# A change to a kernel

A Trainium2 kernel in raw Bass. Each change is traced through the code before it is run; then its result is given, and at the end why.

## The inputs

From the reference program:

~~~python
kernel_name = 'mk_prb_d1_jaxref_r8_7519e2'
~~~

The reference program's inputs, by name, type and shape:

~~~text
L0_attn_x: float32 [4, 1024, 128]
L0_attn_rby: float32 [3]
L0_attn_Wq: float32 [128, 128]
L0_attn_bq: float32 [128]
L0_attn_Wk: float32 [128, 128]
L0_attn_bk: float32 [128]
L0_attn_Wv: float32 [128, 128]
L0_attn_bv: float32 [128]
L0_attn_Wo: float32 [128, 128]
L0_attn_bo: float32 [128]
L0_attn_ln_gamma: float32 [128]
L0_attn_ln_beta: float32 [128]
L0_ffn_gate_w: float32 [128, 8]
L0_ffn_gate_b: float32 [8]
L0_ffn_w1: float32 [8, 128, 512]
L0_ffn_b1: float32 [8, 512]
L0_ffn_w2: float32 [8, 512, 128]
L0_ffn_b2: float32 [8, 128]
~~~

## The kernel

This version passes the check below. Parts that the changes do not touch are left out, as marked.

~~~python
from contextlib import ExitStack
import concourse.bass as bass
from concourse import mybir
F32 = mybir.dt.float32
BF16 = mybir.dt.bfloat16
F32R = mybir.dt.float32r
ALU = mybir.AluOpType
ACT = mybir.ActivationFunctionType
AX_X = mybir.AxisListType.X
P = 128
B, S, D = 4, 1024, 128
H, DK = 16, 8
NT = S // P
E, F = 8, 512
FT = F // P
CH = 512
NC = S // CH
U = 4
NG = H // U
NU = B * NG
NW = NU * NC
PARTS = 3
PROD = PARTS * PARTS * DK
KR = 96
KR2 = KR + PARTS
RING = 4
HALF = 2 * S
ITEMS = 16
LEAD = 3
PI = 3.14159265358979
PI_DOWN = 3.1415925
TILES = E * FT
CHUNKS = B * NC
LAG = 2
PARTS_STORES = PARTS * NG * 16
TAIL_STEPS = 16
TENSION = abs(1.0 - 1.0)
PHASE = 0.1
EPS_ADAPTIVE = 0.1 * 1.2246467991473532e-16
ROUND = 1.5 * 2.0 ** 23
TWO_PI_HI = 6.28125
TWO_PI_LO = 6.283185307179586 - 6.28125
class Chain:
    def __init__(self, eng, sem):
        self.eng, self.sem, self.n, self.base, self.outer = eng, sem, 0, 0, []
    def done(self, ins):
        ins.then_inc(self.sem, 1)
        self.n += 1
    def settle(self):
        self.eng.wait_ge(self.sem, self.base + self.n)
    def link(self, ins):
        self.done(ins)
        self.settle()
    def turn(self, i, per_turn):
        self.outer.append((self.base, self.n, per_turn))
        self.base = self.base + i * per_turn
    def end_turns(self, turns):
        self.base, start, per_turn = self.outer.pop()
        assert self.n - start == per_turn, (self.n - start, per_turn)
        self.n = start + turns * per_turn
def row(vec, n=P):
    return vec.partition_broadcast(n)
def build(nc, x, rby, wqT, bq, wkT, bk, wvT, bv, woT, bo, gamma, beta, gate_w, gate_b, w1, b1T, w2, b2T,
          ident_in, freq, pos, rank_in, out):
    with ExitStack() as whole:
        def sb(ctx, name, shape, dt=F32):
            return ctx.enter_context(nc.sbuf_tensor(name, shape, dt))
        def sem(name):
            return whole.enter_context(nc.semaphore(name))
        qk_parts = nc.dram_tensor("qk_parts", (2, NU, PARTS, DK, U, S), BF16, kind="Internal").ap()
        mask_rows = nc.dram_tensor("mask_rows", (B, E, S), BF16, kind="Internal").ap()
        xp_rows = nc.dram_tensor("xp_rows", (B, S, D), F32, kind="Internal").ap()
        attn_sums = nc.dram_tensor("attn_sums", (2, B, P, S), F32, kind="Internal").ap()
        bank = whole.enter_context(nc.psum_tensor("bank", [P, 8, CH], F32))
        X = sb(whole, "X", [P, B * NT, D])
        V = sb(whole, "V", [P, B * NT, D])
        ident = sb(whole, "ident", [P, P])
        wo = sb(whole, "wo", [P, D])
        bo_row = sb(whole, "bo_row", [P, D])
        gam_row = sb(whole, "gam_row", [P, D])
        beta_row = sb(whole, "beta_row", [P, D])
        coef = sb(whole, "coef", [P, 16])
        RED, BLUE, YELLOW, QSCALE, LN_EPS, OUT_FACTOR, DEN2, ROOT, TMP, GAM = (coef[:, i:i + 1] for i in range(10))
        vectors_in = sem("vectors_in")
        weights_in = sem("weights_in")
        experts_in = sem("experts_in")
        x_in = [sem(f"x_in{b}") for b in range(B)]
        setup_done = sem("setup_done")
        q_scaled = sem("q_scaled")
        pe_ready = sem("pe_ready")
        centred = sem("centred")
        root_ready = sem("root_ready")
        var_ready = sem("var_ready")
        std_ready = sem("std_ready")
        angle_ready = sem("angle_ready")
        sine_ready = sem("sine_ready")
        dve_chain = sem("dve_chain")
        act_chain = sem("act_chain")
        pool_chain = sem("pool_chain")
        xn_ready = sem("xn_ready")
        xp_ready = sem("xp_ready")
        xn_turned = sem("xn_turned")
        xp_turned = sem("xp_turned")
        xnT_ready = sem("xnT_ready")
        xpT_ready = sem("xpT_ready")
        gate_ready = sem("gate_ready")
        q_ready = sem("q_ready")
        k_ready = sem("k_ready")
        v_ready = sem("v_ready")
        xn_split = sem("xn_split")
        xp_stored = sem("xp_stored")
        q_read = sem("q_read")
        k_read = sem("k_read")
        v_read = sem("v_read")
        q_rest = sem("q_rest")
        k_rest = sem("k_rest")
        q_second = sem("q_second")
        k_second = sem("k_second")
        q_parts = sem("q_parts")
        k_parts = sem("k_parts")
        q_stored = sem("q_stored")
        k_stored = sem("k_stored")
        mask_ready = sem("mask_ready")
        mask_turned = sem("mask_turned")
        maskT_ready = sem("maskT_ready")
        mask_stored = sem("mask_stored")
        mask_spread = sem("mask_spread")
        prob_in = sem("prob_in")
        prob_exp = sem("prob_exp")
        high_ready = sem("high_ready")
        low_ready = sem("low_ready")
        hid_ready = sem("hid_ready")
        hid_relu = sem("hid_relu")
        hid_split = sem("hid_split")
        hid_used = sem("hid_used")
        sum_read = sem("sum_read")
        acc_ready = sem("acc_ready")
        acc_turned = sem("acc_turned")
        base_ready = sem("base_ready")
        beta_added = sem("beta_added")
        late_in = sem("late_in")
        ones_set = sem("ones_set")
        blank_ready = sem("blank_ready")
        pads_first = sem("pads_first")
        pads_rest = sem("pads_rest")
        unit_in = sem("unit_in")
        item_ready = sem("item_ready")
        item_read = sem("item_read")
        max_ready = sem("max_ready")
        max_turned = sem("max_turned")
        maxT_ready = sem("maxT_ready")
        maxT_parts = sem("maxT_parts")
        max_in = sem("max_in")
        logits_ready = sem("logits_ready")
        exp_out = sem("exp_out")
        v_staged = sem("v_staged")
        av_done = sem("av_done")
        sums_out = sem("sums_out")
        sums_stored = sem("sums_stored")
        sums_in = sem("sums_in")
        outT_ready = sem("outT_ready")
        proj_ready = sem("proj_ready")
        xpb_ready = sem("xpb_ready")
        y_ready = sem("y_ready")
        row_var = sem("row_var")
        row_std = sem("row_std")
        row_scale = sem("row_scale")
        row_norm = sem("row_norm")
        gam_done = sem("gam_done")
        result_ready = sem("result_ready")
        tail_chain = sem("tail_chain")
        result_out = sem("result_out")
        tail_in = [sem(f"tail_in{b}") for b in range(B)]
        tail_xp = [sem(f"tail_xp{b}") for b in range(B)]
        def two_banks(i):
            return bank[:, i:i + 2, :].rearrange("p c s -> p (c s)")
        with ExitStack() as experts:
            W1H = sb(experts, "W1H", [P, E, F], F32R)
            W2H = sb(experts, "W2H", [P, E, F], F32R)
            W1L = sb(experts, "W1L", [P, E, F], F32R)
            W2L = sb(experts, "W2L", [P, E, F], F32R)
            B1 = sb(experts, "B1", [P, E, FT])
            B2 = sb(experts, "B2", [P, E])
            XTH = sb(experts, "XTH", [P, B * S], F32R)
            XTL = sb(experts, "XTL", [P, B * S], F32R)
            with ExitStack() as one:
                wq, wk, wv = (sb(one, n, [P, D]) for n in ("wq", "wk", "wv"))
                gw = sb(one, "gw", [P, E])
                gb_row = sb(one, "gb_row", [P, E])
                bv_row = sb(one, "bv_row", [P, D])
                bqk = sb(one, "bqk", [P, 2])
                rden = sb(one, "rden", [P, D // 2])
                posc = sb(one, "posc", [P, NT])
                ang = sb(one, "ang", [P, NT, D // 2])
                turns_ = sb(one, "turns_", [P, NT, D // 2])
                pe_ = sb(one, "pe_", [P, NT, D])
                bn = sb(one, "bn", [P, B * NT, 6])
                mean_var = sb(one, "mean_var", [P, B * NT, 2])
                stat = sb(one, "stat", [P, 3, B * NT])
                var, std, rstd = (stat[:, i, :] for i in range(3))
                xc = sb(one, "xc", [P, NT, D])
                xs = sb(one, "xs", [P, NT, D])
                xnT = sb(one, "xnT", [P, S])
                xpT = sb(one, "xpT", [P, S])
                q32 = sb(one, "q32", [P, S])
                k32 = sb(one, "k32", [P, S])
                parts = sb(one, "parts", [P, 2, PARTS, S], BF16)
                gate = sb(one, "gate", [P, 8, NT, E])
                few = sb(one, "few", [P, 8, NT])
                order = sb(one, "order", [P, E])
                mask = sb(one, "mask", [P, NT, E])
                maskT = sb(one, "maskT", [E, S], BF16)
                raw = sb(one, "raw", [P, 2, E // B, F])
                half_sin = turns_
                def tiles(t, b):
                    return t[:, bass.ds(b * NT, NT), :]
                def spread(t):
                    return t.unsqueeze(2).to_broadcast([P, NT, E])
                ranks = order[:].unsqueeze(1).to_broadcast([P, NT, E])
                with nc.Block() as block:
                    @block.sync
                    def _(sp):
# ... lines 223 to 229 left out
                        def move(b, first=False):
                            if not first:
                                sp.wait_ge(low_ready, 2 * b)
                            pair = bass.ds(b * (E // B), E // B)
# ... lines 234 to 260 left out
                    def _(act):
# ... lines 262 to 273 left out
                        def front(b, first=False):
                            if not first:
                                act.wait_ge(gate_ready, b)
                                act.wait_ge(xn_split, b)
# ... lines 278 to 284 left out
                            act.wait_ge(q_scaled, 1)
                            if not first:
                                act.wait_ge(q_parts, b)
                                act.wait_ge(q_stored, b * PARTS_STORES)
# ... lines 289 to 291 left out
                            nc.scalar.activation(parts[:, 0, 0, :], two_banks(4), ACT.Identity, bias=bqk[:, 0:1],
                                                 scale=QSCALE).then_inc(q_read, 1)
                            if not first:
                                act.wait_ge(k_parts, b)
                                act.wait_ge(k_stored, b * PARTS_STORES)
# ... lines 297 to 303 left out
                            nc.scalar.copy(parts[:, 1, 1, :], k32[:]).then_inc(k_second, 1)
                            if not first:
                                act.wait_ge(mask_stored, b * 16)
                            act.wait_ge(mask_turned, b + 1)
                            nc.scalar.copy(maskT[:], bank[0:E, 6:8, :].rearrange("p c s -> p (c s)")).then_inc(maskT_ready, 1)
                            if not first:
                                act.wait_ge(low_ready, 2 * b)
                            act.wait_ge(experts_in, b * (3 * 16) + 3 * 16)
# ... lines 312 to 318 left out
                    def _(dve):
# ... lines 320 to 368 left out
                        def normalise(b, first=False):
                            if not first:
                                dve.wait_ge(xn_turned, b)
                                dve.wait_ge(xp_ready, b)
                            at = bass.ds(b * NT, NT)
                            v.tensor_tensor(xc[:], tiles(X, b), mean_var[:, at, 0:1].to_broadcast([P, NT, D]),
                                            ALU.subtract).then_inc(centred, 1)
                            dve.wait_ge(centred, b + 1)
                            v.tensor_tensor(xc[:], xc[:], stat[:, 2, at].unsqueeze(2).to_broadcast([P, NT, D]),
                                            ALU.mult).then_inc(xn_ready, 1)
                        GATE_STEPS = 16
# ... lines 380 to 415 left out
                        with dve.Fori(0, B - 1) as b:
                            ch.turn(b, GATE_STEPS)
                            front(b)
                            ch.end_turns(B - 1)
                        front(B - 1, ahead=False)
                    @block.gpsimd
                    def _(pool):
                        tt = nc.gpsimd.tensor_tensor
                        def encode(b, first=False):
                            pool.wait_ge(xn_ready, b + 1)
                            if not first:
                                pool.wait_ge(xp_turned, b)
                                pool.wait_ge(xp_stored, b * 16)
                            tt(xs[:], xc[:], pe_[:], ALU.add).then_inc(xp_ready, 1)
# ... lines 430 to 448 left out
                    def _(pe):
                        mm, turned = nc.tensor.matmul, nc.tensor.transpose
                        pe.wait_ge(weights_in, 5 * 16)
                        def front(b, first=False):
                            if not first:
                                pe.wait_ge(k_read, 2 * b)
                            pe.wait_ge(xn_ready, b + 1)
                            for t in range(NT):
                                last = turned(bank[:, t // 4, (t % 4) * P:(t % 4 + 1) * P], xc[:, t, :], ident[:])
                            last.then_inc(xn_turned, 1)
                            if not first:
                                pe.wait_ge(v_read, b)
                            pe.wait_ge(xp_ready, b + 1)
                            for t in range(NT):
                                last = turned(bank[:, 2 + t // 4, (t % 4) * P:(t % 4 + 1) * P], xs[:, t, :], ident[:])
                            last.then_inc(xp_turned, 1)
                            if not first:
                                pe.wait_ge(maskT_ready, b)
                            pe.wait_ge(xnT_ready, 2 * b + 2)
# ... lines 468 to 488 left out
            HIDDEN = (0, 1, 6, 7)
            CREDIT_SPLIT, CREDIT_USED, CREDIT_RELU, CREDIT_SUM, CREDIT_BASE = 2, 4, 8, 2, 1
            with ExitStack() as one:
                mask_all = sb(one, "mask_all", [P, 2, E, CH], BF16)
                hid = sb(one, "hid", [P, 2, CH])
                HH = sb(one, "HH", [P, FT, CH], F32R)
                HL = sb(one, "HL", [P, FT, CH], F32R)
                masked = sb(one, "masked", [P, 2, CH])
                acc = sb(one, "acc", [P, CH])
                with nc.Block() as block:
                    @block.sync
                    def _(sp):
                        def load_mask(c):
                            b, half = c >> 1, c & 1
                            if not isinstance(c, int):
                                b = b & (B - 1)
                                sp.compute_val(b)
                                sp.compute_val(half)
                                sp.wait_ge(mask_spread, c * 16)
                                sp.wait_ge(sum_read, (c - 1) * E + CREDIT_SUM)
                            elif c:
                                sp.wait_ge(mask_spread, c * 16)
                            sp.dma_start(mask_all[:, bass.ds(half, 1)].rearrange("p o e s -> p (o e) s"),
# ... lines 512 to 519 left out
                    def _(act):
                        with act.Fori(0, CHUNKS) as c:
                            for j in range(TILES):
                                e, t, n = j // FT, j % FT, c * TILES + j
                                act.wait_ge(hid_ready, n + 1)
                                act.wait_ge(hid_split, n - 1 + CREDIT_SPLIT)
                                act.wait_ge(hid_used, n - 3 + CREDIT_USED)
                                nc.scalar.activation(hid[:, j % 2, :], bank[:, HIDDEN[t], :], ACT.Relu,
                                                     bias=B1[:, e, t:t + 1]).then_inc(hid_relu, 1)
                                nc.scalar.activation(HH[:, t, :], bank[:, HIDDEN[t], :], ACT.Relu,
                                                     bias=B1[:, e, t:t + 1]).then_inc(hid_relu, 1)
                    @block.vector
                    def _(dve):
# ... lines 533 to 538 left out
                        def split(c, j):
                            n = c * TILES + j
                            dve.wait_ge(hid_relu, 2 * n + 2 + CREDIT_RELU)
                            v.tensor_tensor(HL[:, j % FT, :], hid[:, j % 2, :], HH[:, j % FT, :].bitcast(F32),
                                            ALU.subtract).then_inc(hid_split, 1)
                        def take(c, e, first=False):
                            n = c * E + e
                            dve.wait_ge(hid_used, n * FT + FT + CREDIT_USED)
                            if e == 0:
                                dve.wait_ge(mask_spread, c * 16 + 16)
                                if not first:
                                    dve.wait_ge(acc_turned, c)
                            dst = acc[:] if e == 0 else masked[:, e % 2, :]
                            v.scalar_tensor_tensor(dst, bank[:, 2 + e % 2, :], B2[:, e:e + 1],
                                                   mask_all[:, bass.ds(c & 1, 1), e, :].rearrange("p o s -> p (o s)"),
                                                   ALU.add, ALU.mult).then_inc(sum_read, 1)
                        def add(c, e):
                            dve.wait_ge(sum_read, c * E + e + 1 + CREDIT_SUM)
                            if e > 1:
                                dve.wait_ge(acc_ready, c * (E - 1) + e - 1)
                            v.tensor_tensor(acc[:], acc[:], masked[:, e % 2, :], ALU.add).then_inc(acc_ready, 1)
                        def give(c):
                            dve.wait_ge(acc_turned, c + 1)
                            xt = X[:, bass.ds(c * (NT // NC), NT // NC), :]
                            v.tensor_tensor(xt, xt, bank[:, 5, :].rearrange("p (t d) -> p t d", d=D),
                                            ALU.add).then_inc(base_ready, 1)
                        def chunk(c, first=False):
                            for j in range(TILES):
                                e = j // FT
                                split(c, j)
                                if j % FT == 2 and e:
                                    take(c, e - 1, first)
                                if j % FT == 3 and e > 1:
                                    add(c, e - 1)
                                if not first and j == 2:
                                    take(c - 1, E - 1)
                                if not first and j == 3:
                                    add(c - 1, E - 1)
                                if not first and j == 7:
                                    give(c - 1)
                        dve.wait_ge(beta_added, B)
                        chunk(0, first=True)
                        with dve.Fori(1, CHUNKS) as c:
                            chunk(c)
                        take(CHUNKS - 1, E - 1)
                        add(CHUNKS - 1, E - 1)
                        give(CHUNKS - 1)
                    @block.gpsimd
                    def _(pool):
                        for b in range(B):
                            xt = X[:, b * NT:(b + 1) * NT, :]
                            nc.gpsimd.tensor_tensor(xt, xt, beta_row[:].unsqueeze(1).to_broadcast([P, NT, D]),
                                                    ALU.add).then_inc(beta_added, 1)
                    @block.tensor
                    def _(pe):
                        mm, turned = nc.tensor.matmul, nc.tensor.transpose
                        def first_weights(c, j):
                            e, t, n = j // FT, j % FT, c * TILES + j
                            pe.wait_ge(hid_relu, 2 * (n - 3) + CREDIT_RELU)
                            dst, cols, at = bank[:, HIDDEN[t], :], slice(t * P, (t + 1) * P), bass.ds(c * CH, CH)
                            mm(dst, W1H[:, e, cols], XTH[:, at], start=True, stop=False)
                            mm(dst, W1H[:, e, cols], XTL[:, at], start=False, stop=False)
                            mm(dst, W1L[:, e, cols], XTH[:, at], start=False, stop=True).then_inc(hid_ready, 1)
                        def second_weights(c, j):
                            e, t = j // FT, j % FT
                            if t == 0:
                                pe.wait_ge(sum_read, c * E + e - 1 + CREDIT_SUM)
                            pe.wait_ge(hid_split, c * TILES + j + 1 + CREDIT_SPLIT)
                            dst, cols = bank[:, 2 + e % 2, :], slice(t * P, (t + 1) * P)
                            mm(dst, W2H[:, e, cols], HH[:, t, :], start=(t == 0), stop=False)
                            mm(dst, W2H[:, e, cols], HL[:, t, :], start=False, stop=False)
                            last = mm(dst, W2L[:, e, cols], HH[:, t, :], start=False, stop=(t == FT - 1))
                            last.then_inc(hid_used, 1)
                        def turn(c):
                            pe.wait_ge(acc_ready, c * (E - 1) + E - 1)
                            pe.wait_ge(base_ready, c + CREDIT_BASE)
                            for t in range(NT // NC):
                                last = turned(bank[:, 5, t * P:(t + 1) * P], acc[:, t * P:(t + 1) * P], ident[:])
                            last.then_inc(acc_turned, 1)
                        def chunk(c, first=False):
                            for j in range(TILES):
                                first_weights(c, j)
                                if j >= LAG:
                                    second_weights(c, j - LAG)
                                elif not first:
                                    second_weights(c - 1, TILES + j - LAG)
                                if j == 5 and not first:
                                    turn(c - 1)
                        chunk(0, first=True)
                        with pe.Fori(1, CHUNKS) as c:
                            chunk(c)
                        second_weights(CHUNKS - 1, TILES - 2)
                        second_weights(CHUNKS - 1, TILES - 1)
                        turn(CHUNKS - 1)
        STEPS = NT
        WIDE = (4, 5, 0, 1)
        CREDIT_AV, CREDIT_EXP, CREDIT_ITEM, CREDIT_PAIR = STEPS, 2, 2, 1
        CREDIT_MAX, CREDIT_SUMS = PARTS * 16, 2 * U * 16
        UC = U * S
        LOADS = 2 * PARTS
        CREDIT_UNIT = LOADS * 16
        with ExitStack() as two:
            QS = sb(two, "QS", [KR2, RING * UC], BF16)
            KS = sb(two, "KS", [KR2, RING * UC], BF16)
            probs = sb(two, "probs", [P, 2, U, CH])
            VS = sb(two, "VS", [P, STEPS, U, 32])
            row_max = sb(two, "row_max", [P, ITEMS])
            neg_max = sb(two, "neg_max", [P, ITEMS])
            maxT = sb(two, "maxT", [ITEMS, P])
            zeros = sb(two, "zeros", [ITEMS, P])
            max_rest = sb(two, "max_rest", [ITEMS, P])
            max_parts = sb(two, "max_parts", [ITEMS, PARTS, P], BF16)
            sums = sb(two, "sums", [P, 2, CH])
            blank = sb(two, "blank", [KR - PROD, S], BF16)
            one_row = sb(two, "one_row", [PARTS, S], BF16)
            with nc.Block() as block:
                @block.sync
                def _(sp):
                    def ahead(*values):
                        for value in values:
                            if not isinstance(value, int):
                                sp.compute_val(value)
                    def load_unit(u):
                        slot = u & (RING - 1)
                        ahead(slot)
                        cols = bass.ds(slot * UC, UC)
                        sp.wait_ge(unit_in, u * (LOADS * 16) + CREDIT_UNIT)
                        for i in range(PARTS):
                            rows = slice(i * PARTS * DK, (i + 1) * PARTS * DK)
                            sp.dma_start(KS[rows, cols], qk_parts[1, bass.ds(u, 1)].rearrange(
                                "o n d u s -> (o n d) (u s)")).then_inc(unit_in, 16)
                            q = qk_parts[0, bass.ds(u, 1), i].rearrange("o d u s -> (o d) (u s)")
                            sp.dma_start(QS[rows, cols], q.unsqueeze(0).to_broadcast([PARTS, DK, UC])).then_inc(unit_in, 16)
                    def load_max(v):
                        slot = v & (2 * RING - 1)
                        ahead(slot)
                        sp.wait_ge(maxT_parts, v + 2)
                        sp.wait_ge(max_in, v * (PARTS * 16) + CREDIT_MAX)
                        for n in range(PARTS):
                            sp.dma_start(QS[KR + n:KR + n + 1, bass.ds(slot * HALF, HALF)],
                                         max_parts[:, n, :]).then_inc(max_in, 16)
                    def store_sums(w):
                        b, g, c = (w >> 3) & (B - 1), (w >> 1) & (NG - 1), w & (NC - 1)
                        ahead(b, g, c)
                        sp.wait_ge(sums_out, w + 1 + CREDIT_PAIR)
                        sp.wait_ge(sums_stored, w * (U * 16) + CREDIT_SUMS)
                        for u in range(U):
                            dst = attn_sums[:, bass.ds(b, 1), bass.ds(g * (U * DK) + u * DK, DK), bass.ds(c * CH, CH)]
                            sp.dma_start(dst.rearrange("m o d q -> (m o) d q"),
                                         sums[32 * u:32 * u + 2 * DK, bass.ds(c, 1), :]).then_inc(sums_stored, 16)
                    with sp.Fori(0, RING) as u:
                        load_unit(u)
                    with sp.Fori(0, LEAD) as v:
                        load_max(v)
                    load_max(LEAD)
                    with sp.Fori(0, NU - RING) as u:
                        store_sums(2 * u)
                        load_max(2 * u + (LEAD + 1))
                        store_sums(2 * u + 1)
                        ahead((u + RING) & (RING - 1))
                        sp.wait_ge(av_done, u * (NC * STEPS) + (NC * STEPS + CREDIT_AV))
                        load_unit(u + RING)
                        load_max(2 * u + (LEAD + 2))
                    with sp.Fori(2 * (NU - RING), NW - LEAD - 1) as w:
                        store_sums(w)
                        load_max(w + (LEAD + 1))
                    with sp.Fori(NW - LEAD - 1, NW) as w:
                        store_sums(w)
                    sp.wait_ge(sums_stored, NW * (U * 16) + CREDIT_SUMS)
                @block.tensor
                def _(pe):
                    mm = nc.tensor.matmul
                    def max_item(i, v):
                        if i == 0:
                            pe.wait_ge(unit_in, (v >> 1) * (LOADS * 16) + (LOADS * 16 + CREDIT_UNIT))
                        pe.wait_ge(item_read, v * ITEMS + (i - 1 + CREDIT_ITEM))
                        head, tile = i // NT, i % NT
                        at = (v & 7) * HALF + head * S
                        for c in range(NC):
                            last = mm(bank[:, 2 * (i % 2) + c, :], QS[0:KR, bass.ds(at + tile * P, P)],
                                      KS[0:KR, bass.ds(at + c * CH, CH)], start=True, stop=True)
                        last.then_inc(item_ready, 1)
                    def turn_max(v):
                        pe.wait_ge(max_ready, v + 1)
                        nc.tensor.transpose(bank[0:ITEMS, 7, 0:P], neg_max[:], ident[:]).then_inc(max_turned, 1)
                    def logits(w, t, u, wide=False, after_narrow=False):
                        if t == 0 and u == 0:
                            pe.wait_ge(max_in, (w >> 1) * (2 * PARTS * 16) + (2 * PARTS * 16 + CREDIT_MAX))
                        back = U if wide and not (after_narrow and t == 0) else 2
                        pe.wait_ge(exp_out, w * (STEPS * U) + (t * U + u + 1 - back + CREDIT_EXP))
                        at = ((w >> 1) & (RING - 1)) * UC + u * S
                        mm(bank[:, WIDE[u] if wide else 4 + u % 2, :], KS[:, bass.ds(at + t * P, P)],
                           QS[:, bass.ds(at + (w & 1) * CH, CH)], start=True, stop=True).then_inc(logits_ready, 1)
                    def product(w, t):
                        if t == 0:
                            pe.wait_ge(sums_out, w + CREDIT_PAIR)
                        pe.wait_ge(v_staged, (w >> 1) * STEPS + (t + 1))
                        pe.wait_ge(exp_out, w * (STEPS * U) + (t * U + U + CREDIT_EXP))
                        for u in range(U):
                            last = mm(bank[32 * u:32 * u + 32, 6, :], VS[:, t, u, :], probs[:, t % 2, u, :],
                                      start=(t == 0), stop=(t == STEPS - 1))
                        last.then_inc(av_done, 1)
                    def pair(w, items=True, turn=True, before=True):
                        wide = dict(wide=not items, after_narrow=turn)
                        if not items and turn:
                            pe.wait_ge(item_read, NW * ITEMS + CREDIT_ITEM)
                        for t in range(STEPS):
                            logits(w, t, 0, **wide)
                            if items:
                                max_item(2 * t, w + LEAD)
                            logits(w, t, 1, **wide)
                            if t:
                                product(w, t - 1)
                            elif before:
                                product(w - 1, STEPS - 1)
                            logits(w, t, 2, **wide)
                            if turn and t == 1:
                                turn_max(w + (LEAD - 1))
                            if items:
                                max_item(2 * t + 1, w + LEAD)
                            logits(w, t, 3, **wide)
                    pe.wait_ge(pads_first, 2 * 16)
                    for i in range(ITEMS):
                        max_item(i, 0)
                    pe.wait_ge(pads_rest, 3 * 16)
                    with pe.Fori(1, LEAD) as v:
                        for i in range(ITEMS):
                            max_item(i, v)
                            if i == 3:
                                turn_max(v - 1)
                    pair(0, before=False)
                    with pe.Fori(1, NW - LEAD) as w:
                        pair(w)
                    pair(NW - LEAD, items=False)
                    with pe.Fori(NW - LEAD + 1, NW) as w:
                        pair(w, items=False, turn=False)
                    product(NW - 1, STEPS - 1)
                @block.scalar
                def _(act):
                    def pad(dst, src, signal):
                        rows, times = src.shape[0], dst.shape[1] // S
                        act.dma_start(dst.rearrange("p (n s) -> p n s", s=S),
                                      src[:].unsqueeze(1).to_broadcast([rows, times, S])).then_inc(signal, 16)
                    act.wait_ge(blank_ready, 2)
                    for operand in (KS, QS):
                        pad(operand[PROD:KR, 0:UC], blank, pads_first)
                    for operand in (KS, QS):
                        pad(operand[PROD:KR, UC:RING * UC], blank, pads_rest)
                    pad(KS[KR:KR2, :], one_row, pads_rest)
                    def exponentials(w, wide):
                        for t in range(STEPS):
                            act.wait_ge(av_done, w * STEPS + (t - 1 + CREDIT_AV))
                            for u in range(U):
                                act.wait_ge(logits_ready, w * (STEPS * U) + (t * U + u + 1))
                                nc.scalar.activation(probs[:, t % 2, u, :], bank[:, WIDE[u] if wide else 4 + u % 2, :],
                                                     ACT.Exp).then_inc(exp_out, 1)
                    with act.Fori(0, NW - LEAD) as w:
                        exponentials(w, wide=False)
                    with act.Fori(NW - LEAD, NW) as w:
                        exponentials(w, wide=True)
                @block.vector
                def _(dve):
                    v_ = nc.vector
                    v_.memset(blank[:], 0.0).then_inc(blank_ready, 1)
                    v_.memset(one_row[:], 1.0).then_inc(blank_ready, 1)
                    v_.memset(row_max[:, 0:1], 0.0).then_inc(item_read, CREDIT_ITEM)
                    v_.memset(row_max[:, 1:2], 0.0).then_inc(exp_out, CREDIT_EXP)
                    v_.memset(row_max[:, 2:3], 0.0).then_inc(av_done, CREDIT_AV)
                    v_.memset(row_max[:, 3:4], 0.0).then_inc(sums_stored, CREDIT_SUMS)
                    v_.memset(row_max[:, 4:5], 0.0).then_inc(max_in, CREDIT_MAX)
                    v_.memset(row_max[:, 7:8], 0.0).then_inc(unit_in, CREDIT_UNIT)
                    v_.memset(row_max[:, 5:6], 0.0).then_inc(sums_out, CREDIT_PAIR)
                    v_.memset(row_max[:, 6:7], 0.0).then_inc(maxT_parts, 1)
                    def reduce_item(i, v):
                        dve.wait_ge(item_ready, v * ITEMS + (i + 1))
                        v_.tensor_reduce(row_max[:, i:i + 1], two_banks(2 * (i % 2)), AX_X,
                                         ALU.max).then_inc(item_read, 1)
                    def negate(v):
                        dve.wait_ge(item_read, v * ITEMS + (ITEMS + CREDIT_ITEM))
                        v_.tensor_scalar(neg_max[:], row_max[:], -1.0, None, ALU.mult).then_inc(max_ready, 1)
                        dve.wait_ge(max_ready, v + 1)
                    def take_turned(v):
                        dve.wait_ge(max_turned, v + 1)
                        dve.wait_ge(maxT_parts, v + 1)
                        v_.tensor_copy(maxT[:], bank[0:ITEMS, 7, 0:P]).then_inc(maxT_ready, 1)
                    def take_sums(w):
                        dve.wait_ge(av_done, w * STEPS + (STEPS + CREDIT_AV))
                        dve.wait_ge(sums_stored, w * (U * 16) + CREDIT_SUMS - U * 16)
                        v_.tensor_copy(sums[:, bass.ds(w & 1, 1), :].rearrange("p o q -> p (o q)"),
                                       bank[:, 6, :]).then_inc(sums_out, 1)
                    def pair(w, items=True, turn=True, before=True):
                        if before:
                            take_sums(w - 1)
                        for t in range(STEPS):
                            if items:
                                reduce_item(2 * t, w + LEAD)
                            if turn and t == 2:
                                take_turned(w + (LEAD - 1))
                            if items:
                                reduce_item(2 * t + 1, w + LEAD)
                        if items:
                            negate(w + LEAD)
                    for i in range(ITEMS):
                        reduce_item(i, 0)
                    negate(0)
                    with dve.Fori(1, LEAD) as v:
                        for i in range(ITEMS):
                            reduce_item(i, v)
                            if i == 4:
                                take_turned(v - 1)
                        negate(v)
                    pair(0, before=False)
                    with dve.Fori(1, NW - LEAD) as w:
                        pair(w)
                    pair(NW - LEAD, items=False)
                    with dve.Fori(NW - LEAD, NW) as w:
                        take_sums(w)
                @block.gpsimd
                def _(pool):
                    ch = Chain(pool, pool_chain)
                    def stage_v(u, t):
                        pool.wait_ge(av_done, u * (NC * STEPS) + (t + 1))
                        pool.wait_ge(ones_set, 1)
                        at = bass.ds(((u >> 2) & (B - 1)) * NT + t, 1)
                        nc.gpsimd.tensor_copy(VS[:, t, :, 0:DK],
                                              V[:, at, bass.ds((u & (NG - 1)) * (U * DK), U * DK)].rearrange(
                                                  "p o (u d) -> p (o u) d", d=DK)).then_inc(v_staged, 1)
                    def split_max(v):
                        pool.wait_ge(maxT_ready, v + 1)
                        pool.wait_ge(max_in, v * (PARTS * 16) + CREDIT_MAX)
                        pool.wait_ge(ones_set, 1)
                        ch.link(nc.gpsimd.tensor_tensor(max_parts[:, 0, :], maxT[:], zeros[:], ALU.add))
                        ch.link(nc.gpsimd.tensor_tensor(max_rest[:], maxT[:], max_parts[:, 0, :], ALU.subtract))
                        ch.link(nc.gpsimd.tensor_tensor(max_parts[:, 1, :], max_rest[:], zeros[:], ALU.add))
                        nc.gpsimd.tensor_tensor(max_parts[:, 2, :], max_rest[:], max_parts[:, 1, :],
                                                ALU.subtract).then_inc(maxT_parts, 1)
                    nc.gpsimd.memset(zeros[:], 0.0)
                    nc.gpsimd.memset(VS[:], 1.0).then_inc(ones_set, 1)
                    for t in range(STEPS):
                        stage_v(0, t)
                    split_max(0)
                    split_max(1)
                    with pool.Fori(0, NU - 1) as u:
                        ch.turn(u, 2 * 3)
                        split_max(2 * u + 2)
                        stage_v(u + 1, 0)
                        stage_v(u + 1, 1)
                        split_max(2 * u + 3)
                        for t in range(2, STEPS):
                            stage_v(u + 1, t)
                        ch.end_turns(NU - 1)
        with ExitStack() as three:
            numer = sb(three, "numer", [P, B, S])
            denom = sb(three, "denom", [P, B, S])
            XP = sb(three, "XP", [P, B * NT, D])
            outT = sb(three, "outT", [P, 2, S])
            y = sb(three, "y", [P, 2, NT, D])
            result = sb(three, "result", [P, 2, NT, D])
            bn2 = sb(three, "bn2", [P, NT, 6])
            mean_var2 = sb(three, "mean_var2", [P, NT, 2])
            v8, s8, r8, shift = (sb(three, n, [P, 2, NT]) for n in ("v8", "s8", "r8", "shift"))
            with nc.Block() as block:
                @block.sync
                def _(sp):
                    ov = out.rearrange("b (t p) d -> b p t d", p=P)
                    for b in range(B):
                        for m, dst in ((1, denom), (0, numer)):
                            sp.dma_start(dst[:, b, :], attn_sums[m, b]).then_inc(tail_in[b], 16)
                        sp.dma_start(XP[:, b * NT:(b + 1) * NT, :],
                                     xp_rows[b].rearrange("(t p) d -> p t d", p=P)).then_inc(tail_xp[b], 16)
                    for b in range(B):
                        sp.wait_ge(result_ready, b + 1)
                        sp.dma_start(ov[b], result[:, b % 2]).then_inc(result_out, 16)
                        sp.wait_ge(result_out, b * 16 + 16)
                @block.scalar
                def _(act):
                    for b in range(B):
                        act.wait_ge(row_var, b + 1)
                        nc.scalar.activation(s8[:, b % 2], v8[:, b % 2], ACT.Sqrt).then_inc(row_std, 1)
                        act.wait_ge(row_scale, b + 1)
                        for t in range(NT):
                            last = nc.scalar.activation(y[:, b % 2, t, :], y[:, b % 2, t, :], ACT.Identity,
                                                        bias=shift[:, b % 2, t:t + 1], scale=r8[:, b % 2, t:t + 1])
                        last.then_inc(row_norm, NT)
                @block.tensor
                def _(pe):
                    for b in range(B):
                        pe.wait_ge(outT_ready, b + 1)
                        if b >= 2:
                            pe.wait_ge(y_ready, b - 1)
                        for t in range(NT):
                            last = nc.tensor.matmul(bank[:, 2 * (b % 2) + t // 4, (t % 4) * P:(t % 4 + 1) * P],
                                                    outT[:, b % 2, t * P:(t + 1) * P], wo[:], start=True, stop=True)
                        last.then_inc(proj_ready, 1)
                @block.vector
                def _(dve):
                    v = nc.vector
                    ch = Chain(dve, tail_chain)
                    def divide(b):
                        dve.wait_ge(tail_in[b], 32)
                        if b >= 2:
                            dve.wait_ge(proj_ready, b - 1)
                        ch.link(v.reciprocal(denom[:, b, :], denom[:, b, :]))
                        v.scalar_tensor_tensor(outT[:, b % 2, :], numer[:, b, :], OUT_FACTOR, denom[:, b, :],
                                               ALU.mult, ALU.mult).then_inc(outT_ready, 1)
                    def statistics(b):
# ... lines 945 to 959 left out
                    def scale_rows(b):
                        h = b % 2
                        dve.wait_ge(row_std, b + 1)
                        ch.link(v.reciprocal(r8[:, h], s8[:, h]))
                        ch.link(v.tensor_tensor(r8[:, h], r8[:, h], v8[:, h], ALU.mult))
                        ch.link(v.tensor_tensor(r8[:, h], r8[:, h], s8[:, h], ALU.add))
                        ch.link(v.tensor_scalar(r8[:, h], r8[:, h], 0.5, None, ALU.mult))
                        ch.link(v.reciprocal(r8[:, h], r8[:, h]))
                        v.scalar_tensor_tensor(shift[:, h], mean_var2[:, :, 0], -1.0, r8[:, h], ALU.mult,
                                               ALU.mult).then_inc(row_scale, 1)
                        dve.wait_ge(row_scale, b + 1)
                    def gammas(b):
                        h = b % 2
                        dve.wait_ge(row_norm, (b + 1) * NT)
                        v.tensor_tensor(y[:, h], y[:, h], gam_row[:].unsqueeze(1).to_broadcast([P, NT, D]),
                                        ALU.mult).then_inc(gam_done, 1)
# ... lines 976 to 987 left out
                    def residual(b):
                        pool.wait_ge(tail_xp[b], 16)
                        xp = XP[:, b * NT:(b + 1) * NT, :]
                        tt(xp, xp, bo_row[:].unsqueeze(1).to_broadcast([P, NT, D]), ALU.add).then_inc(xpb_ready, 1)
# ... lines 992 to 1000 left out
def kernel(**inputs):
# ... lines 1002 to 1004 left out
    def take(name):
        return np.asarray(inputs[name])
# ... lines 1007 to 1023 left out
    for name, a in laid.items():
        arrays[f"in_{name}"] = np.ascontiguousarray(a)
        args.append(nc.dram_tensor(f"in_{name}", arrays[f"in_{name}"].shape, mybir.dt.from_np(a.dtype),
                                   kind="ExternalInput").ap())
    out = nc.dram_tensor("out_0", (B, S, D), F32, kind="ExternalOutput").ap()
# ... lines 1029 to 1031 left out
~~~

## The check

Each version is built for the chip and then run in the instruction-level simulator with its race detector on. The run must end, and the outputs must be finite and agree with the reference within bounds. A version can fail by a data race, a semaphore race, a deadlock, NaN or inf, wrong values, a read of memory that it has not written, or a refusal by the build. The simulator fills memory that was never written with NaN and refuses most reads of bytes that still belong to an earlier tile.

## Change 1, to the kernel above

~~~diff
--- before.py
+++ after.py
@@ -34,6 +34,7 @@
 LAG = 2
 PARTS_STORES = PARTS * NG * 16
 TAIL_STEPS = 16
+ORDER = "01IPT23I"
 TENSION = abs(1.0 - 1.0)
 PHASE = 0.1
 EPS_ADAPTIVE = 0.1 * 1.2246467991473532e-16
@@ -743,20 +744,21 @@
                         if not items and turn:
                             pe.wait_ge(item_read, NW * ITEMS + CREDIT_ITEM)
                         for t in range(STEPS):
-                            logits(w, t, 0, **wide)
-                            if items:
-                                max_item(2 * t, w + LEAD)
-                            logits(w, t, 1, **wide)
-                            if t:
-                                product(w, t - 1)
-                            elif before:
-                                product(w - 1, STEPS - 1)
-                            logits(w, t, 2, **wide)
-                            if turn and t == 1:
+                            k = 0
+                            for what in (ORDER if items else "01P23"):
+                                if what in "0123":
+                                    logits(w, t, int(what), **wide)
+                                elif what == "I":
+                                    max_item(2 * t + k, w + LEAD)
+                                    k += 1
+                                elif what == "P" and t:
+                                    product(w, t - 1)
+                                elif what == "P" and before:
+                                    product(w - 1, STEPS - 1)
+                                elif what == "T" and turn and t == 1:
+                                    turn_max(w + (LEAD - 1))
+                            if "T" not in ORDER and turn and t == 2:
                                 turn_max(w + (LEAD - 1))
-                            if items:
-                                max_item(2 * t + 1, w + LEAD)
-                            logits(w, t, 3, **wide)
                     pe.wait_ge(pads_first, 2 * 16)
                     for i in range(ITEMS):
                         max_item(i, 0)
~~~

### Trace

1. The diff, hunk by hunk.
   - Hunk 1 adds a module constant, `ORDER = "01IPT23I"`.
   - Hunk 2 rewrites the step body of the TensorE `pair`. The four logits, the two items, the product and the turn are now issued by walking a string: `ORDER` when `items`, otherwise `"01P23"`. A trailing test `if "T" not in ORDER and turn and t == 2` issues `turn_max` as well. Banks touched: 0–3 (items), 4 and 5 (narrow logits), 4, 5, 0, 1 (wide logits), 6 (products), 7 (turn). Semaphores touched: `exp_out`, `item_read`, `item_ready`, `unit_in`, `max_in`, `max_ready`, `max_turned`, `logits_ready`, `sums_out`, `v_staged`, `av_done`. No shape or buffer changes.

2. Constants: B=4, NG=4, so NU=16; NC=2, so NW=32; LEAD=3, ITEMS=16, STEPS=8. The `pair` calls are `pair(0, before=False)`, `pair(w)` for w=1..28, `pair(29, items=False)`, and `pair(w, items=False, turn=False)` for w=30, 31.

3. Order within a step with items. Before: L0, item 2t, L1, P, L2, turn at t=1, item 2t+1, L3. After: L0, L1, item 2t, P, turn at t=1, L2, L3, item 2t+1. `k` starts at 0 each step and goes to 1 after the first "I", so the items are 2t and 2t+1, and `max_item(0, ...)` still comes first. All 16 items are issued, in ascending order.

4. Can the moved logits block? `logits` narrow waits for `exp_out` at `w*32 + 4t+u+1-2+2`. Taking off the credit of 2, L1 at (w=1, t=0) needs 32 real exponentials, that is all of pair 0. ScalarE at (0, t=7) waits for `av_done` with `t - 1 + CREDIT_AV`, so it needs 6 real products of pair 0; product(0,5) was issued in step 6 of pair 0. L1 therefore passes before product(0,7), which is issued two entries later. At a middle step (w=5, t=4) L2 needs the real count 5*32+17, so exponential u=0 of that step; that needs product(5,2), issued in step 3. This closes.

5. Can the moved items block? `max_item` needs item i-2 reduced. At pair w, t=0, the items 0 and 1 need the last items of the previous v, which VectorE reduced in its `pair(w-1)`. Item 2, at t=1, needs item 0 of v=w+3, reduced after `take_sums(w-1)`, which waits for product(w-1,7). That product is issued at t=0 by the "P" entry. This closes.

6. Could the turn move past something it needs? `turn_max(w+2)` waits for `max_ready` at w+3, given by `negate(w+2)` at the end of VectorE's `pair(w-1)`. All the items it depends on were issued in TensorE's `pair(w-1)`. `negate` comes before `take_sums(w-1)` on VectorE, so nothing later is needed. Rewriting `neg_max` is `negate(w+3)`, which follows `take_turned(w+2)` and its wait on `max_turned`. Bank 7 is rewritten only after a `max_ready` that follows the previous `take_turned` on VectorE, whose queue the Trainium skill describes as strict FIFO. No new conflict.

7. Do the moved matmuls share a bank with a reader? Items write banks `2*(i%2)+c`, guarded by `item_read`; logits write 4 and 5, guarded by `exp_out`; the product writes 6, guarded at t=0 by `sums_out`. These waits sit inside the helpers and travel with them. The wide banks 0 and 1 at pair 29 follow `pe.wait_ge(item_read, NW * ITEMS + CREDIT_ITEM)`, so all 512 items are reduced first. No race appears here.

8. The path without items. `pair(29, items=False)` has `turn=True` by default. The string is `"01P23"`, which holds no "T", so the branch `elif what == "T" and turn and t == 1` is never reached. Does the trailing test make up for it? It reads `"T" not in ORDER`; `ORDER` is `"01IPT23I"`, which does hold a "T", so the test is False. It looks at `ORDER` rather than at the string being walked. Hence `turn_max(29 + 2) = turn_max(31)` is issued nowhere in that pair; the old code issued it at t=1 whatever `items` was.

9. Count of `max_turned`. The lead-in `Fori(1, 3)` issues turn_max(0) and (1); `pair(0)` issues (2); pairs 1..28 issue (3)..(30). That makes 31 increments. Pairs 30 and 31 have `turn=False`. The final value is 31.

10. Who waits for 32? VectorE's `pair(NW - LEAD, items=False)` is untouched: at t=2 it calls `take_turned(31)`, which does `dve.wait_ge(max_turned, 32)`. The only increment is the `then_inc(max_turned, 1)` in `turn_max`. VectorE stops there after `take_sums(28)`.

11. Could the others still release it? `maxT_ready` stays at 31, so GpSimd stops in `split_max(31)` (u=14, `2*u+3`) at the wait for 32. `maxT_parts` then stays at 32 with its initial 1, while `load_max(31)` waits for 33, so SP stops at w=27 of `Fori(24, 28)`. Unit 15 never gets its second max: `logits(30, 0, 0)` waits for `max_in` at 15*96+96+48 = 1584, and only 31 loads of 48 plus the credit, 1536, arrive. TensorE stops at pair 30, and ScalarE stops waiting for its logits. No engine later issues the missing turn.

12. Does anything fail sooner? Pairs 0 to 28 were followed in steps 4 to 7 and stay ordered, with the same operands and the same matmul groups. Products still run t=0..7 in order into bank 6. The new names are plain Python strings and integers, and no new operand is introduced. The left-out lines belong to earlier or later blocks and do not decide this.

13. Weighing: the one fault is certain on every schedule, since 31 increments cannot meet a wait for 32. The forecast is a hang near the end of the attention block, with VectorE held on `max_turned` and the other engines behind it.

Verdict before the run: it deadlocks (chance of passing: 2 in 100).

### Result

The version deadlocked.

~~~text
DeadlockException: Deadlock detected!
simulate(): machine quiescent with 6 timeline(s) still parked — deadlock:
  The program has branches, so an instruction said to be still to come may never run.
  Core 0: DVE is stuck at I-5343 (EventSemaphore, just before kernel.py:825): max_turned (Sem169) is 31 and must be >= 32. Everything found on this core that adds to it has run; PE I-3713 (Matmult, kernel.py:724) is the last in program order.
  Core 0: PE is stuck at I-6212 (FusedRegOps): max_in (Sem172) is 1536 and must be >= 1584. SP I-2994 (DMACopy, kernel.py:679) adds 16 on each pass of its loop, and SP is stuck in that loop at I-6127; 2 more instructions would add to it.
  Core 0: PL is stuck at I-6267 (FusedRegOps, just before kernel.py:872): maxT_ready (Sem170) is 31 and must be >= 32. DVE I-5344 (TensorCopy, kernel.py:825) would add 1, but comes 1 instruction after I-5343, where DVE is stuck.
  Core 0: ACT is stuck at I-4917 (Activation, kernel.py:795): logits_ready (Sem173) is 960 and must be >= 961. PE I-4317 (Matmult, kernel.py:731) would add 1, but comes 5 instructions after I-6212, where PE is stuck; 31 more instructions would add to it.
  Core 0: SP is stuck at I-6127 (FusedRegOps, just before kernel.py:679): maxT_parts (Sem171) is 32 and must be >= 33. PL I-5451 (TensorTensor, kernel.py:875) adds 1 on each pass of its loop, and PL is stuck in that loop at I-6267; 1 more instruction would add to it.
~~~

## Trying a fix

Steps 8 to 11 found this: DVE's `max_turned` at 31 against 32 is the missing `turn_max(31)`, and the other four waits follow from it. A repair must issue that turn once; a "T" in the walked string, with the test reading that string, does so in pair 29.

~~~diff
--- before.py
+++ after.py
@@ -746,5 +746,6 @@
                         for t in range(STEPS):
                             k = 0
-                            for what in (ORDER if items else "01P23"):
+                            walk = ORDER if items else "01PT23"
+                            for what in walk:
                                 if what in "0123":
                                     logits(w, t, int(what), **wide)
@@ -758,5 +759,5 @@
                                 elif what == "T" and turn and t == 1:
                                     turn_max(w + (LEAD - 1))
-                            if "T" not in ORDER and turn and t == 2:
+                            if "T" not in walk and turn and t == 2:
                                 turn_max(w + (LEAD - 1))
                     pe.wait_ge(pads_first, 2 * 16)
~~~

Pair 29 now issues `turn_max(31)` at t=1, so `max_turned` reaches 32. Its wait, `max_ready` at 32, is met by `negate(31)` at the end of VectorE's pair 28, whose items TensorE has already issued. Pairs 30 and 31 still skip the turn through `turn=False`. The turn writes bank 7 alone. The remaining risk is a fault in the last pairs that the hang hid, but their logits and products keep the old order. Chance of passing: 95 in 100.

The patched version passed the check.

The run confirms that pair 29's turn now comes and that the last pairs finish (the patched version was not run on a chip). The patch cures the fault: it restores the missing increment, adds no wait but the one inside `turn_max(31)`, which the kernel also had before the change, and keeps the order that the change set out. The second hunk is not proven, since both strings hold a "T" and the trailing test stays false; it guards an `ORDER` without one against a second turn in pair 29.

## Why change 1 failed

The rule that decides comes from the code: a wait for a count needs increments that add up to it, whatever the schedule. Before the change, the test `if turn and t == 1` stood outside `if items`, so every pair with `turn` issued its turn. A chip would hang too (not run); the Trainium skill's page on debugging hangs lists unsatisfiable semaphore waits as a cause.

The trace in hindsight. The forecast was right. Step 8 decided it, by seeing that the fallback examines `ORDER` and not the string being walked; steps 9 and 10 turned that into a count and hold. The message bears out the stops named in steps 10 and 11. The failing run got past pairs 0 to 28, which agrees with steps 4 to 7, and the patched version completes the remaining pairs. The deciding steps rested on no left-out line.

To carry over. When inline instructions are replaced by walking an order string that has a variant per mode, count each signalling instruction for every mode, and check that a fallback tests the variant actually walked.
